# A change to a kernel

A Trainium2 kernel in raw Bass. Each change is traced through the code before it is run; then its result is given, and at the end why.

## The inputs

From the reference program:

~~~python
kernel_name = 'mk_adj_preln_d2_adj_r2_85e8ca'
~~~

The reference program's inputs, by name, type and shape:

~~~text
x: float32 [32, 256, 256]
adj: float32 [32, 256, 256]
L0_gnn_W: float32 [256, 512]
L1_gnn_W1: float32 [512, 256]
L1_gnn_b1: float32 [512]
L1_gnn_gamma: float32 [512]
L1_gnn_beta: float32 [512]
L1_gnn_W2: float32 [256, 512]
L1_gnn_b2: float32 [256]
~~~

## The kernel

This version passes the check below. Parts that the changes do not touch are left out, as marked.

~~~python
from contextlib import ExitStack
import concourse.bass as bass
from concourse import mybir
ALU = mybir.AluOpType
ACT = mybir.ActivationFunctionType
F32 = mybir.dt.float32
F32R = mybir.dt.float32r
P = 128
EPS_LN = 1e-5
EPS_DEG = 1e-6
TINY = 1.1754944e-38
class Graph:
    def __init__(self, round_, off, total):
        self.round, self.off, self.total = round_, off, total
        self.slot, self.slot4 = off % 2, off % 4
        self.last = isinstance(round_, int) and off == total - 1
        self.exists = not isinstance(round_, int) or 0 <= off < total
    def plus(self, n):
        return Graph(self.round, self.off + n, self.total)
    def index(self):
        return self.round * 4 + self.off
    def count(self, per, part=None):
        return self.round * (4 * per) + (per * self.off + (per if part is None else part))
    def dma_count(self):
        return self.round * 32 + 16 * (self.off // 2 + 1)
    def spread_count(self):
        return self.round * 32 + 16 * ((self.off - 1) // 2)
    def x_count(self):
        return self.round * 16 + 16 * (self.off // 4 + 1)
def gnn_two_layers_kernel(nc, x, xT, adjT, WabT, W1T, b1, gamma, beta, W2T, b2, out):
    B, N, F = x.shape
    O2 = WabT.shape[1]
    HID = W1T.shape[1]
    NC, HC = N // P, HID // P
    assert N == F == 2 * P and O2 == 2 * F and HID == 4 * P and B % 2 == 0
# ... lines 36 to 39 left out
    with ExitStack() as ctx:
        def sb(name, shape, dt=F32):
            return ctx.enter_context(nc.sbuf_tensor(name, shape, dt))
        def sem(name):
            return ctx.enter_context(nc.semaphore(name))
# ... lines 45 to 49 left out
        W1T_raw = sb("W1T_raw", [P, NC, HID])
        W2T_raw = sb("W2T_raw", [P, HC, F])
        gamma_s = sb("gamma_s", [P, HC])
        beta_s = sb("beta_s", [P, HC])
        W2g = sb("W2g", [P, HC, F])
        gamma_n, w2_mean = sb("gamma_n", [P, HC]), sb("w2_mean", [P, F])
        W2c = sb("W2c", [P, HC, F])
        Wab_hi, Wab_lo = sb("Wab_hi", [P, NC, O2], F32R), sb("Wab_lo", [P, NC, O2], F32R)
        W1_hi, W1_lo = sb("W1_hi", [P, NC, HID], F32R), sb("W1_lo", [P, NC, HID], F32R)
        W2_hi, W2_lo = sb("W2_hi", [P, HC, F], F32R), sb("W2_lo", [P, HC, F], F32R)
        b1_bc = sb("b1_bc", [P, HID])
        b2_bc = sb("b2_bc", [P, NC, F])
        cb_bc = sb("cb_bc", [P, F])
        x_s = [sb(f"x_s{i}", [P, NC, F]) for i in range(4)]
# ... lines 64 to 69 left out
        rstd1 = [sb(f"rstd1_{i}", [P, NC]) for i in range(2)]
        xT_s = [sb(f"xT_s{i}", [P, NC, N]) for i in range(2)]
        zT = sb("zT", [P, NC, N])
        hT_hi = [sb(f"hT_hi{i}", [P, NC, N], F32R) for i in range(2)]
        hT_lo = [sb(f"hT_lo{i}", [P, NC, N], F32R) for i in range(2)]
        V_hi, V_lo = sb("V_hi", [P, NC, F + 2], F32R), sb("V_lo", [P, NC, F], F32R)
        Q1 = sb("Q1", [P, NC, F])
        deg, rdeg = sb("deg", [P, NC]), sb("rdeg", [P, NC])
        x1 = sb("x1", [P, NC, F])
        stats2, mv2 = sb("stats2", [P, NC, 6]), sb("mv2", [P, NC, 2])
        ve2, nm2, rstd2, nmr2 = (sb(n, [P, NC]) for n in ("ve2", "nm2", "rstd2", "nmr2"))
        h2 = sb("h2", [P, NC, F])
        h2_hi, h2_lo = sb("h2_hi", [P, NC, F], F32R), sb("h2_lo", [P, NC, F], F32R)
# ... lines 83 to 96 left out
        ve_last, rstd_last_s = sb("ve_last", [P, NC]), sb("rstd_last", [P, NC])
        gT_hi, gT_lo = sb("gT_hi", [P, NC, HC, P], F32R), sb("gT_lo", [P, NC, HC, P], F32R)
        q = sb("q", [P, NC, F])
        q_hi, q_lo = sb("q_hi", [P, NC, F], F32R), sb("q_lo", [P, NC, F], F32R)
        y = [sb(f"y{i}", [P, NC, F]) for i in range(2)]
        bank = [ctx.enter_context(nc.psum_tensor(f"bank{i}", [P, 512], F32)) for i in range(8)]
        def chunks(t):
            return t[:, :].rearrange("p (c n) -> p c n", c=NC)
        ps_R = [bank[1], bank[2]]
# ... lines 106 to 112 stand in the diff
        def ps_QV(g):
            return [bank[3], bank[5]] if isinstance(g.round, int) and g.off == 1 else [bank[2], bank[3]]
        def ps_uT(g):
            return chunks(bank[3] if g.last else bank[0])
        def ps_w1(g):
            return [bank[4], bank[2]] if g.last else [bank[5], bank[6]]
        def ps_y(g):
            if not isinstance(g.round, int) or g.off < B - 3:
                return [bank[5][:, 0:F], bank[5][:, F:2 * F]]
            return [bank[i][:, 0:F] for i in ((5, 2), (5, 3), (4, 2))[g.off - (B - 3)]]
        w1_loaded, w2_loaded, rows_loaded, y_last_stored = map(sem, ("w1_loaded", "w2_loaded", "rows_loaded", "y_last_stored"))
        wab_loaded = [sem(f"wab_loaded{i}") for i in range(NC)]
        mean_stored = [sem(f"mean_stored{i}") for i in range(2)]
        mean_spread = [sem(f"mean_spread{i}") for i in range(2)]
        x_loaded = [sem(f"x_loaded{i}") for i in range(4)]
        xT_loaded = [sem(f"xT_loaded{i}") for i in range(2)]
# ... lines 129 to 135 stand in the diff
                 "V_lo_ready stats1_ready mv1_ready uT_lo_ready HT_ready cnt1_ready Be_ready Be_hi_ready Be_lo_ready y_done conv1_ready "
                 "B_lo_ready nmean3_ready var3_ready deg_ready rdeg_ready agg_ready gT_lo_ready x1_ready "
                 "stats2_ready mv2_ready hT_lo_ready A_lo_ready Drec_ready Dn_ready h2_hi_ready qf_ready "
                 "adj_lo_ready w_lo_ready ve1_ready rstd1_ready zT_ready ve3_ready rstd3_ready ve2_ready rstd2_ready "
# ... lines 140 to 146 stand in the diff
         V_lo_ready, stats1_ready, mv1_ready, uT_lo_ready, HT_ready, cnt1_ready, Be_ready, Be_hi_ready, Be_lo_ready, y_done, conv1_ready,
         B_lo_ready, nmean3_ready, var3_ready, deg_ready, rdeg_ready, agg_ready, gT_lo_ready, x1_ready,
         stats2_ready, mv2_ready, hT_lo_ready, A_lo_ready, Drec_ready, Dn_ready, h2_hi_ready, qf_ready,
         adj_lo_ready, w_lo_ready, ve1_ready, rstd1_ready, zT_ready, ve3_ready, rstd3_ready, ve2_ready, rstd2_ready,
         norm2_ready, x1b_ready, h2_lo_ready, q_lo_ready, ypart_ready) = (s[n] for n in names)
        LOOP_FROM, LOOP_ROUNDS = 1, (B - 5) // 4
        def run(eng, step, fill, drain):
            for part in fill:
                part()
# ... lines 156 to 161 left out
        g0, g1, g2, g3, g4 = (Graph(0, k, B) for k in range(5))
# ... lines 163 to 165 left out
        def _(sp):
# ... lines 167 to 178 left out
            def store_means(g):
                sp.wait_ge(mv1_ready, g.count(1))
# ... lines 181 to 189 left out
            def step(b):
                done, far, next_ = b.plus(-1), b.plus(3), b.plus(4)
# ... lines 192 to 197 left out
                if done.exists:
                    store_y(done)
                if next_.exists:
                    store_means(next_)
            def fill():
# ... lines 203 to 212 left out
                load_x(g2)
                sp.dma_start(W1T_raw[:, :, :], W1T.rearrange("(c p) o -> p c o", p=P)).then_inc(w1_loaded, 16)
# ... lines 215 to 219 left out
                load_xT(g2)
                load_adj(g2)
                store_means(g3)
            def drain():
                store_y(z0)
                store_y(z1)
                for c in range(NC):
                    sp.wait_ge(y_last_done, c + 1)
# ... lines 228 to 233 left out
        def _(pool):
            def constants():
                pool.memset(ident[:, :], 0.0).then_inc(const_zeroed, 1)
                pool.memset(ones[:, :], 1.0)
                pool.memset(per_hidden[:, :], 1.0 / HID)
                pool.memset(neg_half[:, :], -0.5)
                pool.memset(neg_one[:, :], -1.0)
                pool.memset(eps_ln[:, :], EPS_LN)
                pool.memset(V_hi[:, :, F:F + 2].bitcast(F32), 1.0)
                pool.memset(B_hi[:, :, N:N + 2].bitcast(F32), 0.0)
                pool.memset(B_lo[:, :, N:N + 2].bitcast(F32), 0.0).then_inc(const_zeroed, 1)
                pool.wait_ge(const_zeroed, 2)
# ... lines 246 to 258 stand in the diff
                pool.tensor_tensor(gamma_n[:, :], gamma_s[:, :], per_hidden[:, 0:HC], ALU.mult).then_inc(w2_scaled, 1)
            def w2_centre(o):
                pool.tensor_tensor(W2c[:, o, :], W2g[:, o, :], w2_mean[:, :], ALU.subtract).then_inc(w2_centred, 1)
            def w2_low():
                pool.wait_ge(w2_hi_ready, 1)
                for o in range(HC):
                    i = pool.tensor_tensor(W2_lo[:, o, :], W2c[:, o, :], W2_hi[:, o, :].bitcast(F32), ALU.subtract)
                i.then_inc(w2_ready, 1)
            def B_low_first():
                pool.wait_ge(Be_lo_ready, 1)
                pool.tensor_tensor(B_lo[:, :, 0:N], HT[:, :, :].bitcast(F32),
                                   Be_lo[:, :].unsqueeze(2).to_broadcast([P, NC, N]), ALU.mult).then_inc(B_lo_ready, NC)
            def q_low(g):
                for c in range(NC):
                    pool.wait_ge(q_hi_ready, g.count(NC, c + 1))
                    pool.tensor_tensor(q_lo[:, c, :], q[:, c, :], q_hi[:, c, :].bitcast(F32),
                                       ALU.subtract).then_inc(q_lo_ready, 1)
            def norm2(g):
                pool.wait_ge(mv2_ready, g.count(1))
                pool.tensor_tensor(ve2[:, :], mv2[:, :, 1], eps_ln[:, :], ALU.add)
                pool.tensor_tensor(nm2[:, :], mv2[:, :, 0], neg_one[:, :], ALU.mult).then_inc(ve2_ready, 1)
# ... lines 280 to 282 left out
                pool.tensor_tensor(nmr2[:, :], nm2[:, :], rstd2[:, :], ALU.mult).then_inc(norm2_ready, 1)
            def adj_low(g):
                pool.wait_ge(adj_hi_ready, g.count(1))
                pool.tensor_tensor(adj_lo[:, :, :], adjT_s[g.slot][:, :, :], adj_hi[:, :, :].bitcast(F32),
                                   ALU.subtract).then_inc(adj_lo_ready, 1)
            def h2_low(g):
                pool.wait_ge(h2_hi_ready, g.count(1))
                pool.tensor_tensor(h2_lo[:, :, :], h2[:, :, :], h2_hi[:, :, :].bitcast(F32),
                                   ALU.subtract).then_inc(h2_lo_ready, 1)
            def rstd_1(g):
                if g.plus(-1).exists:
                    pool.wait_ge(rstd1_ready, g.plus(-1).count(1))
                pool.wait_ge(mv1_ready, g.count(1))
                pool.tensor_tensor(ve1[:, :], mv1[g.slot][:, :, 1], eps_ln[:, :], ALU.add).then_inc(ve1_ready, 1)
                pool.wait_ge(ve1_ready, g.count(1))
                if g.plus(-2).exists:
                    pool.wait_ge(V_lo_ready, g.plus(-2).count(NC))
                pool.tensor_tensor(rstd1[g.slot][:, :], ve1[:, :], neg_half[:, :], ALU.pow).then_inc(rstd1_ready, 1)
# ... lines 301 to 305 left out
            def w_low(g):
                pool.wait_ge(B_hi_ready, g.count(1))
                pool.tensor_tensor(B_lo[:, :, N:N + 1], adjT_s[g.slot][:, :, 0:1],
                                   B_hi[:, :, N:N + 1].bitcast(F32), ALU.subtract).then_inc(w_lo_ready, 1)
# ... lines 310 to 315 left out
            def y_part(g):
                pool.wait_ge(x1b_ready, g.count(1))
                pool.wait_ge(h2_ready, g.count(1))
                pool.tensor_tensor(y[g.slot][:, :, :], y[g.slot][:, :, :], h2[:, :, :],
                                   ALU.add).then_inc(ypart_ready, 1)
            def step(b):
                done, first, ahead, far = b.plus(-1), b.plus(1), b.plus(2), b.plus(3)
                if done.exists:
                    q_low(done)
# ... lines 325 to 330 left out
                if first.exists and done.exists:
                    h2_low(first)
                if b.exists:
                    rstd_3(b)
                if ahead.exists:
                    w_low(ahead)
                if first.exists:
                    x1_b2(first)
                    y_part(first)
            def fill():
                constants()
# ... lines 342 to 352 stand in the diff
                pool.wait_ge(w2_mean_ready, 1)
                pool.wait_ge(h2_lo_ready, 1)
                w2_centre(0)
                w2_centre(1)
                w_low(g1)
                w2_centre(2)
# ... lines 359 to 366 stand in the diff
                rstd_3(g0)
                w_low(g2)
                x1_b2(g1)
                y_part(g1)
            def rstd_last(c):
                pool.wait_ge(mv3_ready, c + 1)
                pool.tensor_tensor(ve_last[:, c:c + 1], mv3[:, c, 1:2], eps_ln[:, c:c + 1], ALU.add).then_inc(ve_last_ready, 1)
                pool.wait_ge(ve_last_ready, c + 1)
                pool.tensor_tensor(rstd_last_s[:, c:c + 1], ve_last[:, c:c + 1], neg_half[:, c:c + 1],
                                   ALU.pow).then_inc(rstd_last_ready, 1)
            def drain():
# ... lines 378 to 382 left out
                y_part(z2)
# ... lines 384 to 387 left out
        def _(act):
            def wab_high(k):
                act.wait_ge(wab_loaded[k], 16)
                act.activation(Wab_hi[:, k, :], WabT_raw[:, k, :], ACT.Copy).then_inc(wab_hi_ready, 1)
            def w1_high():
                act.wait_ge(w1_loaded, 16)
                act.activation(W1_hi[:, :, :], W1T_raw[:, :, :], ACT.Copy).then_inc(w1_hi_ready, 1)
            def mean_copy():
                act.wait_ge(w2_sums_ready, 1)
                act.activation(w2_mean[:, :], ps_mean, ACT.Copy).then_inc(w2_mean_ready, 1)
            def w2_scale():
                for o in range(HC):
                    i = act.activation(W2g[:, o, :], W2T_raw[:, o, :], ACT.Copy, scale=gamma_s[:, o:o + 1])
                i.then_inc(w2g_ready, 1)
            def w2_high():
                act.wait_ge(w2_centred, HC)
                act.activation(W2_hi[:, :, :], W2c[:, :, :], ACT.Copy).then_inc(w2_hi_ready, 1)
            def cb_copy():
                act.wait_ge(cb_summed, 1)
                act.activation(cb_bc[:, :], ps_cb, ACT.Copy).then_inc(cb_ready, 1)
            def V_high(g, c):
                act.wait_ge(rstd1_ready, g.count(1))
                act.wait_ge(QV_ready, g.count(NC, c + 1))
                act.activation(V_hi[:, c, 0:F], ps_QV(g)[c][:, F:2 * F], ACT.Copy,
                               scale=rstd1[g.slot][:, c:c + 1])
            def Q_copy(g, c):
                if isinstance(g.round, int) and g.off == 1:
# ... lines 415 to 420 stand in the diff
            def gT_high(g, c):
                act.wait_ge(gT_ready, g.count(NC, c + 1))
                act.activation(gT_hi[:, c, :, :], ps_gT[c], ACT.Copy).then_inc(gT_hi_ready, 1)
            def uT_high(g):
                act.wait_ge(uT_ready, g.count(1))
                act.activation(uT_hi[:, :, :], ps_uT(g), ACT.Copy).then_inc(uT_hi_ready, 1)
            def q_high(g, c):
                act.wait_ge(qf_ready, g.count(NC, c + 1))
                act.activation(q_hi[:, c, :], q[:, c, :], ACT.Copy).then_inc(q_hi_ready, 1)
            def hT_high(g):
                act.wait_ge(zT_ready, g.count(1))
                act.activation(hT_hi[g.slot][:, :, :], z_T(g)[:, :, :], ACT.Relu).then_inc(hT_hi_ready, 1)
# ... lines 433 to 435 left out
            def adj_high(g):
# ... lines 437 to 439 left out
                act.activation(adj_hi[:, :, :], adjT_s[g.slot][:, :, :], ACT.Copy).then_inc(adj_hi_ready, 1)
            def mean_3(g):
                act.wait_ge(g_ready, g.count(NC))
                act.activation(nmean3[:, :], gsum[:, :], ACT.Copy,
                               scale=-(HID ** -1.5)).then_inc(nmean3_ready, 1)
            def h_2(g):
                act.wait_ge(norm2_ready, g.count(1))
                for c in range(NC):
                    i = act.activation(h2[:, c, :], x1[:, c, :], ACT.Relu, scale=rstd2[:, c:c + 1],
                                       bias=nmr2[:, c:c + 1])
                i.then_inc(h2_ready, 1)
            def h2_high(g):
                act.wait_ge(h2_ready, g.count(1))
                act.activation(h2_hi[:, :, :], h2[:, :, :], ACT.Copy).then_inc(h2_hi_ready, 1)
            def squares_3(g_):
                act.wait_ge(nmean3_ready, g_.count(1))
                for c in range(NC):
                    i = act.activation(squares[:, c, :], g[:, c, :], ACT.Square, scale=HID ** -0.5,
                                       bias=nmean3[:, c:c + 1], accum_out=var3[:, c:c + 1])
                i.then_inc(var3_ready, 1)
            def Be_high(g):
                act.wait_ge(Be_ready, g.count(1))
                act.activation(Be_hi[:, :], Be[:, :], ACT.Copy).then_inc(Be_hi_ready, 1)
            def B_high(g):
# ... lines 464 to 466 left out
                act.activation(B_hi[:, :, N:N + 1], adjT_s[g.slot][:, :, 0:1], ACT.Copy)
                for c in range(NC):
                    i = act.activation(B_hi[:, c, 0:N], HT[:, c, :].bitcast(F32), ACT.Copy, scale=Be[:, c:c + 1])
                i.then_inc(B_hi_ready, 1)
            def B_low(g):
                act.wait_ge(Be_lo_ready, g.count(1))
                for c in range(NC):
                    act.activation(B_lo[:, c, 0:N], HT[:, c, :].bitcast(F32), ACT.Copy,
                                   scale=Be_lo[:, c:c + 1]).then_inc(B_lo_ready, 1)
            def step(b):
                done, first, ahead = b.plus(-1), b.plus(1), b.plus(2)
                if b.exists:
                    uT_high(b)
                if first.exists and done.exists:
                    B_low(first)
                if done.exists:
                    for c in range(NC):
                        q_high(done, c)
# ... lines 485 to 489 left out
            def round_from_adj(b):
                first, ahead = b.plus(1), b.plus(2)
                if ahead.exists:
                    adj_high(ahead)
                if b.exists:
                    for c in range(NC):
                        relu_g(b, c)
                if b.exists:
                    gT_high(b, 0)
                if first.exists:
                    A_high(first, 1)
                if b.exists:
                    gT_high(b, 1)
                    mean_3(b)
                if first.exists:
                    h_2(first)
                if ahead.exists:
                    V_high(ahead, 0)
                    Q_copy(ahead, 0)
                if first.exists:
                    h2_high(first)
                if ahead.exists:
                    Be_high(ahead)
                    V_high(ahead, 1)
                    Q_copy(ahead, 1)
                if b.exists:
                    squares_3(b)
# ... lines 517 to 530 stand in the diff
                adj_high(g1)
                A_high(g0, 0)
                A_high(g0, 1)
                w2_scale()
                mean_copy()
                h_2(g0)
                h2_high(g0)
                V_high(g1, 0)
# ... lines 539 to 551 stand in the diff
                q_high(z0, 0)
                q_high(z0, 1)
                relu_g(z1, 0)
                A_high(z2, 0)
                relu_g(z1, 1)
                A_high(z2, 1)
                gT_high(z1, 0)
                h_2(z2)
                h2_high(z2)
# ... lines 561 to 574 left out
        def _(dve):
            def wab_low(k):
                dve.wait_ge(wab_hi_ready, k + 1)
                dve.tensor_tensor(Wab_lo[:, k, :], WabT_raw[:, k, :], Wab_hi[:, k, :].bitcast(F32),
                                  ALU.subtract).then_inc(wab_ready, 1)
            def low_half(ready, count, out_, whole, hi, lo_ready):
                dve.wait_ge(ready, count)
                dve.tensor_tensor(out_, whole, hi.bitcast(F32), ALU.subtract).then_inc(lo_ready, 1)
            def V_low(g, c):
                dve.wait_ge(QV_copied, g.count(NC, c + 1))
# ... lines 585 to 590 stand in the diff
                                         in1=cb_bc[:, :], op0=ALU.mult, op1=ALU.add).then_inc(qf_ready, 1)
            def conv1(g_, c):
                dve.wait_ge(w1out_ready, g_.count(NC, c + 1))
                dve.scalar_tensor_tensor(out=g[:, c, :], in0=ps_w1(g_)[c][:, :], scalar=Dn[g_.slot4][:, c:c + 1],
                                         in1=b1_bc[:, :], op0=ALU.mult, op1=ALU.add).then_inc(conv1_ready, 1)
            def A_low(g, c):
                dve.wait_ge(A_hi_ready, g.count(NC, c + 1))
                dve.tensor_scalar(D[:, c:c + 1], ps_A[c][:, N:N + 1], TINY, None, ALU.max)
                dve.tensor_tensor(A_lo[g.slot4][:, c, :], ps_A[c][:, 0:N],
                                  A_hi[g.slot4][:, c, :].bitcast(F32), ALU.subtract).then_inc(A_lo_ready, 1)
            def D_rec(g):
                dve.wait_ge(A_lo_ready, g.count(NC))
                dve.reciprocal(Drec[:, :], D[:, :]).then_inc(Drec_ready, 1)
            def D_n(g):
                dve.wait_ge(Drec_ready, g.count(1))
                dve.scalar_tensor_tensor(out=Dn[g.slot4][:, :], in0=D[:, :], scalar=TINY, in1=Drec[:, :],
                                         op0=ALU.is_gt, op1=ALU.mult).then_inc(Dn_ready, 1)
            def hT_low(g):
                dve.wait_ge(hT_hi_ready, g.count(1))
                dve.scalar_tensor_tensor(out=hT_lo[g.slot][:, :, :], in0=z_T(g)[:, :, :], scalar=0.0,
                                         in1=hT_hi[g.slot][:, :, :].bitcast(F32), op0=ALU.max,
                                         op1=ALU.subtract).then_inc(hT_lo_ready, 1)
# ... lines 613 to 616 left out
            def centre_xT(g):
                first_three = isinstance(g.round, int) and g.off < 3
# ... lines 619 to 623 left out
                if g.plus(-1).exists:
                    dve.wait_ge(hT_lo_ready, g.plus(-1).count(1))
                    if not (isinstance(g.round, int) and g.off < 3):
                        dve.wait_ge(V_lo_ready, g.plus(-1).count(NC))
                if first_three:
                    i = dve.tensor_tensor(z_T(g)[:, :, :], xT_s[g.slot][:, :, :],
                                          ps_mean1[g.off].unsqueeze(1).to_broadcast([P, NC, N]), ALU.subtract)
                else:
                    i = dve.tensor_tensor(by_chunk(z_T(g)), by_chunk(xT_s[g.slot]),
                                          node_row(mean_bc[g.slot]).unsqueeze(1).to_broadcast([P, NC, NC, P]), ALU.subtract)
                i.then_inc(zT_ready, 1)
            def stats_1(g):
                if g.plus(-2).exists:
                    dve.wait_ge(rstd1_ready, g.plus(-2).count(1))
                dve.wait_ge(x_loaded[g.slot4], g.x_count())
                for c in range(NC):
                    i = dve.bn_stats(stats1[:, c, :], x_s[g.slot4][:, c, :])
                i.then_inc(stats1_ready, 1)
                dve.wait_ge(stats1_ready, g.count(1))
            def aggr_1(g):
                for c in range(NC):
                    i = dve.bn_aggr(mv1[g.slot][:, c, :], stats1[:, c, :])
                i.then_inc(mv1_ready, 1)
            def degrees(g):
                for c in range(NC):
                    dve.wait_ge(R_ready, g.count(NC, c + 1))
                    i = dve.tensor_scalar(deg[:, c:c + 1], ps_R[c][:, F:F + 1], EPS_DEG, None, ALU.max)
# ... lines 651 to 654 left out
            def aggregate(g):
                dve.wait_ge(rdeg_ready, g.count(1))
                for c in range(NC):
                    i = dve.scalar_tensor_tensor(out=ps_R[c][:, 0:F], in0=ps_R[c][:, 0:F], scalar=rdeg[:, c:c + 1],
                                                 in1=Q1[:, c, :], op0=ALU.mult, op1=ALU.add)
                i.then_inc(agg_ready, 1)
            def residual(g):
# ... lines 662 to 664 left out
                for c in range(NC):
                    i = dve.scalar_tensor_tensor(out=x1[:, c, :], in0=ps_R[c][:, 0:F], scalar=0.0,
# ... lines 667 to 677 left out
            def H_T(g):
                dve.wait_ge(adj_loaded[g.slot], g.dma_count())
                if g.plus(-1).exists:
                    dve.wait_ge(A_ready, g.plus(-1).count(NC))
                for c in range(NC):
                    i = dve.tensor_scalar(HT[:, c, :], adjT_s[g.slot][:, c, :], 0.0, None, ALU.not_equal,
                                          ALU.add, accum_out=cnt[:, c:c + 1])
                i.then_inc(HT_ready, 1)
# ... lines 686 to 696 left out
            def B_low(g):
                dve.wait_ge(Be_lo_ready, g.count(1))
                for c in range(NC):
                    dve.tensor_scalar(B_lo[:, c, 0:N], HT[:, c, :].bitcast(F32), Be_lo[:, c:c + 1], None,
                                      ALU.mult).then_inc(B_lo_ready, 1)
# ... lines 702 to 707 left out
            def final_y(g):
                dve.wait_ge(y_ready, g.count(1))
                dve.wait_ge(ypart_ready, g.count(1))
                for c in range(NC):
                    i = dve.scalar_tensor_tensor(out=y[g.slot][:, c, :], in0=ps_y(g)[c],
                                                 scalar=Dn[g.slot4][:, c:c + 1], in1=y[g.slot][:, c, :],
                                                 op0=ALU.mult, op1=ALU.add)
                i.then_inc(y_done, 1)
            def step(b):
                done, first, ahead, next_ = b.plus(-1), b.plus(1), b.plus(2), b.plus(4)
# ... lines 718 to 723 left out
                if done.exists:
                    dve.wait_ge(rstd3_ready, done.count(1))
                    final_q(done, 0)
                if first.exists:
                    deg_rec(first)
                if done.exists:
                    final_q(done, 1)
# ... lines 731 to 735 left out
                if ahead.exists:
                    hT_low(ahead)
# ... lines 738 to 745 left out
                if ahead.exists:
                    H_T(ahead)
# ... lines 748 to 753 left out
                if done.exists:
                    final_y(done)
# ... lines 756 to 759 left out
                if next_.exists:
                    stats_1(next_)
                if first.exists:
                    D_rec(first)
                if next_.exists:
                    aggr_1(next_)
                if ahead.exists:
                    V_low(ahead, 0)
                if first.exists:
                    D_n(first)
                if ahead.exists:
                    Be_low(ahead)
                    V_low(ahead, 1)
            def fill():
# ... lines 774 to 795 stand in the diff
                residual(g0)
# ... lines 797 to 802 stand in the diff
                aggr_1(g3)
                H_T(g1)
                count_1(g1)
                D_rec(g0)
                B_e(g1)
                h2_low(g0)
                D_n(g0)
                Be_high(g1)
                V_low(g1, 0)
                Be_low(g1)
                V_low(g1, 1)
                B_low(g1)
                uT_low(g0)
                centre_xT(g2)
# ... lines 817 to 822 left out
                hT_low(g2)
# ... lines 824 to 826 left out
                H_T(g2)
# ... lines 828 to 830 left out
                count_1(g2)
                gT_low(g0, 0)
                A_low(g1, 1)
                gT_low(g0, 1)
                B_e(g2)
                stats_1(g4)
                h2_low(g1)
                aggr_1(g4)
                D_rec(g1)
                V_low(g2, 0)
# ... lines 841 to 846 stand in the diff
            def aggr_3(c):
                dve.bn_aggr(mv3[:, c, :], stats3[:, c, :]).then_inc(mv3_ready, 1)
            def final_q_last(c):
                dve.wait_ge(rstd_last_ready, c + 1)
                dve.wait_ge(q_ready, z2.count(NC, c + 1))
                dve.scalar_tensor_tensor(out=q[:, c, :], in0=ps_q[c][:, 0:F], scalar=rstd_last_s[:, c:c + 1],
                                         in1=cb_bc[:, :], op0=ALU.mult, op1=ALU.add).then_inc(qf_ready, 1)
            def q_low(c):
                low_half(q_hi_ready, z2.count(NC, c + 1), q_lo[:, c, :], q[:, c, :], q_hi[:, c, :], q_lo_ready)
            def final_y_last(c):
                dve.wait_ge(y_last_ready, c + 1)
                dve.wait_ge(ypart_ready, z2.count(1))
                dve.scalar_tensor_tensor(out=y[z2.slot][:, c, :], in0=ps_y(z2)[c], scalar=Dn[z2.slot4][:, c:c + 1],
                                         in1=y[z2.slot][:, c, :], op0=ALU.mult, op1=ALU.add).then_inc(y_last_done, 1)
            def drain():
# ... lines 862 to 891 left out
                dve.wait_ge(stats3_ready, 1)
# ... lines 893 to 895 left out
                dve.wait_ge(stats3_ready, 2)
# ... lines 897 to 907 left out
        def _(pe):
            def product(out_, pairs):
                for n, (lhsT, rhs) in enumerate(pairs):
                    i = pe.matmul(out_[:, 0:rhs.shape[-1]], lhsT, rhs, start=n == 0, stop=n == len(pairs) - 1)
                return i
            def three(lhs_hi, lhs_lo, rhs_hi, rhs_lo):
                return [pair for k in range(NC)
                        for pair in ((lhs_hi(k), rhs_hi(k)), (lhs_hi(k), rhs_lo(k)), (lhs_lo(k), rhs_hi(k)))]
            def part(c):
# ... lines 917 to 926 stand in the diff
                for _ in range(n):
                    pe.transpose(bank[7][:, 0:P], ones[:, :], ident[:, :])
            def mean_row(g):
                pe.wait_ge(mv1_ready, g.count(1))
                if g.off == 2:
                    pe.wait_ge(w2_mean_ready, 1)
                for c in range(NC):
                    i = pe.transpose(ps_mean1[g.off][:, part(c)], mv1[g.slot][:, c, 0:1].to_broadcast([P, P]),
                                     ident[:, :])
                i.then_inc(mean1_ready, 1)
            def uT(g):
                pe.wait_ge(h2_lo_ready, g.count(1))
                pe.wait_ge(A_lo_ready, g.count(NC))
                for f in range(NC):
                    i = product(ps_uT(g)[:, f, :], three(
                        lambda k: h2_hi[:, k, part(f)], lambda k: h2_lo[:, k, part(f)],
                        lambda k: A_hi[g.slot4][:, k, :], lambda k: A_lo[g.slot4][:, k, :]))
                i.then_inc(uT_ready, 1)
            def R(g):
                pe.wait_ge(V_lo_ready, g.count(NC))
                pe.wait_ge(adj_lo_ready, g.count(1))
                for c in range(NC):
                    product(ps_R[c], three(
                        lambda k: adj_hi[:, k, part(c)], lambda k: adj_lo[:, k, part(c)],
                        lambda k: V_hi[:, k, :], lambda k: V_lo[:, k, :])).then_inc(R_ready, 1)
# ... lines 952 to 959 stand in the diff
                    if c == 0:
                        if e == 0:
                            pe.wait_ge(w_lo_ready, g.count(1))
                        pe.wait_ge(B_lo_ready, g.count(NC, e + 1))
                    i = pe.matmul(ps_A[c][:, 0:N + 2], HT[:, e, part(c)], B_lo[:, e, :], start=False, stop=e == NC - 1)
                i.then_inc(A_ready, 1)
# ... lines 966 to 972 stand in the diff
                            pe.wait_ge(zT_ready, g2.count(1))
                        elif g.last:
                            pe.wait_ge(y_done, z0.count(1))
                        else:
                            pe.wait_ge(qf_ready, g.plus(-1).count(NC))
                    product(ps_w1(g)[c], three(
                        lambda f: uT_hi[:, f, part(c)], lambda f: uT_lo[:, f, part(c)],
                        lambda f: W1_hi[:, f, :], lambda f: W1_lo[:, f, :])).then_inc(w1out_ready, 1)
            def y_out(g):
# ... lines 982 to 984 left out
                for c in range(NC):
                    i = product(ps_y(g)[c], three(
                        lambda k: A_hi[g.slot4][:, k, part(c)], lambda k: A_lo[g.slot4][:, k, part(c)],
                        lambda k: q_hi[:, k, :], lambda k: q_lo[:, k, :]))
                i.then_inc(y_ready, 1)
            def g_transposed(g_, c):
# ... lines 991 to 993 left out
                for o in range(HC):
                    i = pe.transpose(ps_gT[c][:, o, :], g[:, c, part(o)], ident[:, :])
                i.then_inc(gT_ready, 1)
            def y_half(g, k):
                pe.wait_ge(q_lo_ready, g.count(NC, k + 1))
                for c in range(NC):
                    pairs = [(A_hi[g.slot4][:, k, part(c)], q_hi[:, k, :]), (A_hi[g.slot4][:, k, part(c)], q_lo[:, k, :]),
                             (A_lo[g.slot4][:, k, part(c)], q_hi[:, k, :])]
                    for n, (lhsT, rhs) in enumerate(pairs):
                        i = pe.matmul(ps_y(g)[c], lhsT, rhs, start=k == 0 and n == 0, stop=k == 1 and n == 2)
                    if k == 1 and g.last:
                        i.then_inc(y_last_ready, 1)
                if k == 1 and not g.last:
# ... lines 1007 to 1020 stand in the diff
                        pe.wait_ge(w2_ready, 1)
                    if g.plus(1).exists:
                        pe.wait_ge(A_lo_ready, g.plus(1).count(NC))
                    else:
                        pe.wait_ge(qf_ready, z1.count(NC))
                pe.wait_ge(gT_lo_ready, g.count(NC, c + 1))
                product(ps_q[c], [
                    pair for o in range(HC) for pair in (
                        (gT_hi[:, c, o, :], W2_hi[:, o, :]), (gT_hi[:, c, o, :], W2_lo[:, o, :]),
                        (gT_lo[:, c, o, :], W2_hi[:, o, :]))]).then_inc(q_ready, 1)
            def round_from_R(b):
                done, first, ahead = b.plus(-1), b.plus(1), b.plus(2)
                if first.exists:
                    R(first)
                    A(first, 0)
                if b.exists:
                    hidden(b)
                if first.exists:
                    A(first, 1)
                if done.exists:
                    y_out(done)
# ... lines 1042 to 1047 stand in the diff
                    for c in range(NC):
                        q_raw(b, c)
            def step(b):
                uT(b)
                round_from_R(b)
            def fill():
                pe.wait_ge(const_ready, 1)
# ... lines 1055 to 1061 stand in the diff
                A(g0, 1)
# ... lines 1063 to 1069 stand in the diff
                uT(z1)
                R(z2)
                A(z2, 0)
                hidden(z1)
                A(z2, 1)
                pe.wait_ge(conv1_ready, z1.count(NC, 1))
                pe.wait_ge(x1_ready, z2.count(1))
                y_half(z0, 0)
                g_transposed(z1, 0)
# ... lines 1079 to 1093 left out
def kernel(x, adj, L0_gnn_W, L1_gnn_W1, L1_gnn_b1, L1_gnn_gamma, L1_gnn_beta, L1_gnn_W2, L1_gnn_b2):
# ... lines 1095 to 1098 left out
    F = x.shape[2]
    W = np.asarray(L0_gnn_W)
    arrays = {
# ... lines 1102 to 1104 left out
        "WabT": np.ascontiguousarray(W.reshape(W.shape[0], 2, F).transpose(2, 1, 0).reshape(F, -1)),
# ... lines 1106 to 1119 left out
~~~

## The check

Each version is built for the chip and then run in the instruction-level simulator with its race detector on. The run must end, and the outputs must be finite and agree with the reference within bounds. A version can fail by a data race, a semaphore race, a deadlock, NaN or inf, wrong values, a read of memory that it has not written, or a refusal by the build. The simulator fills memory that was never written with NaN and refuses most reads of bytes that still belong to an earlier tile. The race detector takes semaphore waits and drains, with what follows from them, as order. Queue order serves between TensorE's matmuls and transposes, except in the row-tile case below; on another engine it does not order a compute instruction's write after an earlier compute instruction's read, whatever the distance. It also counts as data races, when nothing orders them, two engines on one PSUM bank and 32-partition quadrant, reads included; two matmuls from different row tiles of one tiling mode into one bank and quadrant; and two Pool instructions in which different Q7 cores both read or both write the same 16 partitions, the cores being counted from each operand's start partition. A wait on an engine's compute instruction covers its earlier compute instructions. Most reads of SBUF or PSUM bytes last written under another tensor's name are refused, padding included.

## Change 1, to the kernel above

~~~diff
--- before.py
+++ after.py
@@ -106,7 +106,8 @@
         ps_A = [bank[4], bank[7]]
         ps_gT = [bank[c][:, :].rearrange("p (o n) -> p o n", o=HC) for c in (0, 1)]
         ps_q = [bank[7], bank[6]]
-        ps_mean, ps_cb = bank[6][:, 0:F], bank[7][:, 0:F]
+        ps_mean, ps_cb = bank[6][:, 0:F], bank[5][:, 0:F]
+        ps_V_first, ps_Q_first = [bank[2], bank[3]], [bank[5], bank[6]]
         ps_mean1 = [bank[i][:, 0:N] for i in (6, 0, 6)]
         def z_T(g):
             return zT if isinstance(g.round, int) and g.off < 3 else chunks(bank[3])
@@ -129,7 +130,7 @@
         adj_loaded = [sem(f"adj_loaded{i}") for i in range(2)]
         y_stored = [sem(f"y_stored{i}") for i in range(2)]
         names = ("const_zeroed const_ready "
-                 "wab_hi_ready wab_ready w1_hi_ready w1_ready w2_scaled w2_sums_ready w2_centred cb_summed cb_ready w2_mean_ready w2g_ready stats3_ready mv3_ready ve_last_ready rstd_last_ready y_last_ready y_last_done w2_hi_ready w2_ready "
+                 "wab_hi_ready wab_ready w1_hi_ready w1_ready w2_scaled w2_sums_ready w2_centred cb_summed cb_ready w2_mean_ready w2g_ready stats3_ready mv3_ready ve_last_ready rstd_last_ready V_first_ready V_first_hi_ready y_last_ready y_last_done w2_hi_ready w2_ready "
                  "mean1_ready QV_ready R_ready A_ready uT_ready w1out_ready gT_ready q_ready y_ready "
                  "adj_hi_ready QV_copied uT_hi_ready B_hi_ready g_ready hT_hi_ready gT_hi_ready A_hi_ready "
                  "h2_ready q_hi_ready "
@@ -140,7 +141,7 @@
                  "norm2_ready x1b_ready h2_lo_ready q_lo_ready ypart_ready").split()
         s = {n: sem(n) for n in names}
         (const_zeroed, const_ready,
-         wab_hi_ready, wab_ready, w1_hi_ready, w1_ready, w2_scaled, w2_sums_ready, w2_centred, cb_summed, cb_ready, w2_mean_ready, w2g_ready, stats3_ready, mv3_ready, ve_last_ready, rstd_last_ready, y_last_ready, y_last_done, w2_hi_ready, w2_ready,
+         wab_hi_ready, wab_ready, w1_hi_ready, w1_ready, w2_scaled, w2_sums_ready, w2_centred, cb_summed, cb_ready, w2_mean_ready, w2g_ready, stats3_ready, mv3_ready, ve_last_ready, rstd_last_ready, V_first_ready, V_first_hi_ready, y_last_ready, y_last_done, w2_hi_ready, w2_ready,
          mean1_ready, QV_ready, R_ready, A_ready, uT_ready, w1out_ready, gT_ready, q_ready, y_ready,
          adj_hi_ready, QV_copied, uT_hi_ready, B_hi_ready, g_ready, hT_hi_ready, gT_hi_ready, A_hi_ready,
          h2_ready, q_hi_ready,
@@ -246,13 +247,12 @@
                 pool.affine_select(out=ident[:, :], in_=ident[:, :], compare_op=ALU.not_equal, fill=1.0,
                                    base=0, pattern=[[-1, P]], channel_multiplier=1).then_inc(const_ready, 1)
                 pool.wait_ge(const_ready, 1)
-            def w1_low():
+            def w1_low(k):
                 pool.wait_ge(w1_hi_ready, 1)
-                for k in range(NC):
-                    for o in range(2):
-                        cols = slice(o * F, (o + 1) * F)
-                        i = pool.tensor_tensor(W1_lo[:, k, cols], W1T_raw[:, k, cols], W1_hi[:, k, cols].bitcast(F32),
-                                               ALU.subtract)
+                for o in range(2):
+                    cols = slice(o * F, (o + 1) * F)
+                    i = pool.tensor_tensor(W1_lo[:, k, cols], W1T_raw[:, k, cols], W1_hi[:, k, cols].bitcast(F32),
+                                           ALU.subtract)
                 i.then_inc(w1_ready, 1)
             def gamma_mean():
                 pool.wait_ge(w2_loaded, 48)
@@ -342,11 +342,12 @@
                 rstd_1(g0)
                 adj_low(g0)
                 rstd_1(g1)
-                gamma_mean()
                 B_low_first()
                 w_low(g0)
-                w1_low()
+                gamma_mean()
+                w1_low(0)
                 norm2(g0)
+                w1_low(1)
                 adj_low(g1)
                 rstd_1(g2)
                 pool.wait_ge(w2g_ready, 1)
@@ -359,8 +360,8 @@
                 w2_centre(3)
                 pool.wait_ge(rows_loaded, 16 * (1 + NC))
                 x1_b2(g0)
+                y_part(g0)
                 w2_low()
-                y_part(g0)
                 norm2(g1)
                 rstd_1(g3)
                 adj_low(g2)
@@ -415,6 +416,15 @@
                     act.wait_ge(agg_ready, g0.count(1))
                 act.activation(Q1[:, c, :], ps_QV(g)[c][:, 0:F], ACT.Copy,
                                scale=rstd1[g.slot][:, c:c + 1]).then_inc(QV_copied, 1)
+            def V_high_first(c):
+                act.wait_ge(rstd1_ready, 1)
+                act.wait_ge(V_first_ready, c + 1)
+                act.activation(V_hi[:, c, 0:F], ps_V_first[c][:, 0:F], ACT.Copy,
+                               scale=rstd1[0][:, c:c + 1]).then_inc(V_first_hi_ready, 1)
+            def Q_copy_first(c):
+                act.wait_ge(QV_ready, c + 1)
+                act.activation(Q1[:, c, :], ps_Q_first[c][:, 0:F], ACT.Copy,
+                               scale=rstd1[0][:, c:c + 1]).then_inc(QV_copied, 1)
             def A_high(g, c):
                 act.wait_ge(A_ready, g.count(NC, c + 1))
                 act.activation(A_hi[g.slot4][:, c, :], ps_A[c][:, 0:N], ACT.Copy).then_inc(A_hi_ready, 1)
@@ -517,14 +527,14 @@
                 if ahead.exists:
                     B_high(ahead)
             def fill():
+                wab_high(0)
                 hT_high(g0)
-                wab_high(0)
                 wab_high(1)
                 adj_high(g0)
-                V_high(g0, 0)
-                Q_copy(g0, 0)
-                V_high(g0, 1)
-                Q_copy(g0, 1)
+                V_high_first(0)
+                V_high_first(1)
+                Q_copy_first(0)
+                Q_copy_first(1)
                 B_high(g0)
                 hT_high(g1)
                 w1_high()
@@ -539,13 +549,13 @@
                 Q_copy(g1, 0)
                 V_high(g1, 1)
                 Q_copy(g1, 1)
-                cb_copy()
                 B_high(g1)
                 uT_high(g0)
                 hT_high(g2)
                 w2_high()
                 A_high(g1, 0)
                 round_from_adj(g0)
+                cb_copy()
             def drain():
                 uT_high(z1)
                 B_low(z2)
@@ -585,6 +595,11 @@
                 dve.scalar_tensor_tensor(out=V_lo[:, c, :], in0=ps_QV(g)[c][:, F:2 * F],
                                          scalar=rstd1[g.slot][:, c:c + 1], in1=V_hi[:, c, 0:F].bitcast(F32),
                                          op0=ALU.mult, op1=ALU.subtract).then_inc(V_lo_ready, 1)
+            def V_low_first(c):
+                dve.wait_ge(V_first_hi_ready, c + 1)
+                dve.scalar_tensor_tensor(out=V_lo[:, c, :], in0=ps_V_first[c][:, 0:F], scalar=rstd1[0][:, c:c + 1],
+                                         in1=V_hi[:, c, 0:F].bitcast(F32), op0=ALU.mult,
+                                         op1=ALU.subtract).then_inc(V_lo_ready, 1)
             def final_q(g, c):
                 dve.wait_ge(q_ready, g.count(NC, c + 1))
                 dve.scalar_tensor_tensor(out=q[:, c, :], in0=ps_q[c][:, 0:F], scalar=rstd3[:, c:c + 1],
@@ -774,22 +789,19 @@
                 stats_1(g0)
                 aggr_1(g0)
                 centre_xT(g0)
+                wab_low(0)
                 hT_low(g0)
-                wab_low(0)
                 wab_low(1)
                 stats_1(g1)
+                H_T(g0)
                 aggr_1(g1)
-                H_T(g0)
+                V_low_first(0)
                 count_1(g0)
+                V_low_first(1)
                 B_e(g0)
                 Be_high(g0)
                 Be_low(g0)
-                V_low(g0, 0)
-                V_low(g0, 1)
                 centre_xT(g1)
-                stats_1(g2)
-                hT_low(g1)
-                aggr_1(g2)
                 degrees(g0)
                 deg_rec(g0)
                 aggregate(g0)
@@ -797,6 +809,9 @@
                 stats_2(g0)
                 dve.wait_ge(stats2_ready, 1)
                 aggr_2(g0)
+                hT_low(g1)
+                stats_1(g2)
+                aggr_1(g2)
                 A_low(g0, 0)
                 A_low(g0, 1)
                 stats_1(g3)
@@ -841,6 +856,7 @@
                 D_n(g1)
                 Be_low(g2)
                 V_low(g2, 1)
+                dve.wait_ge(cb_ready, 1)
             def stats_3(c):
                 dve.wait_ge(g_ready, z2.count(NC, c + 1))
                 dve.bn_stats(stats3[:, c, :], g[:, c, :]).then_inc(stats3_ready, 1)
@@ -917,10 +933,10 @@
                 return slice(c * P, (c + 1) * P)
             def w2_sums():
                 pe.wait_ge(w2_scaled, 1)
+                pe.wait_ge(QV_copied, g0.count(NC))
                 product(ps_mean, [(gamma_n[:, o:o + 1].to_broadcast([P, P]), W2T_raw[:, o, :])
                                   for o in range(HC)]).then_inc(w2_sums_ready, 1)
             def cb_sum():
-                pe.wait_ge(A_lo_ready, g0.count(NC))
                 product(ps_cb, [(beta_s[:, o:o + 1].to_broadcast([P, P]), W2T_raw[:, o, :])
                                 for o in range(HC)]).then_inc(cb_summed, 1)
             def warm_up(n):
@@ -952,8 +968,6 @@
             def A(g, c):
                 if c == 0:
                     pe.wait_ge(B_hi_ready, g.count(1))
-                elif isinstance(g.round, int) and g.off == 1:
-                    pe.wait_ge(cb_ready, 1)
                 for e in range(NC):
                     pe.matmul(ps_A[c][:, 0:N + 2], HT[:, e, part(c)], B_hi[:, e, :], start=e == 0, stop=False)
                 for e in range(NC):
@@ -966,7 +980,9 @@
             def hidden(g):
                 pe.wait_ge(uT_lo_ready, g.count(1))
                 if not g.plus(-1).exists:
-                    pe.wait_ge(w1_ready, 1)
+                    pe.wait_ge(w1_ready, NC)
+                elif isinstance(g.round, int) and g.off == 1:
+                    pe.wait_ge(cb_ready, 1)
                 for c in range(NC):
                     if c == 1:
                         if not g.plus(-1).exists:
@@ -1007,14 +1023,28 @@
                     i.then_inc(y_ready, 1)
             def QV(g):
                 pe.wait_ge(hT_lo_ready, g.count(1))
-                if not g.plus(-1).exists:
-                    pe.wait_ge(wab_ready, NC)
-                if g.plus(-1).exists and not (isinstance(g.round, int) and g.off == 1):
+                if isinstance(g.round, int) and g.off == 1:
+                    pe.wait_ge(QV_copied, g0.count(NC))
+                else:
                     pe.wait_ge(x1_ready, g.plus(-1).count(1))
                 for c in range(NC):
                     product(ps_QV(g)[c], three(
                         lambda f: hT_hi[g.slot][:, f, part(c)], lambda f: hT_lo[g.slot][:, f, part(c)],
                         lambda f: Wab_hi[:, f, :], lambda f: Wab_lo[:, f, :])).then_inc(QV_ready, 1)
+            def QV_first():
+                pe.wait_ge(hT_lo_ready, 1)
+                hi, lo = hT_hi[0], hT_lo[0]
+                for half, ps in ((slice(F, 2 * F), ps_V_first), (slice(0, F), ps_Q_first)):
+                    for f in range(NC):
+                        if half.start == F:
+                            pe.wait_ge(wab_ready, f + 1)
+                        for c in range(NC):
+                            pe.matmul(ps[c][:, 0:F], hi[:, f, part(c)], Wab_hi[:, f, half], start=f == 0, stop=False)
+                            pe.matmul(ps[c][:, 0:F], hi[:, f, part(c)], Wab_lo[:, f, half], start=False, stop=False)
+                            i = pe.matmul(ps[c][:, 0:F], lo[:, f, part(c)], Wab_hi[:, f, half], start=False,
+                                          stop=f == NC - 1)
+                            if f == NC - 1:
+                                i.then_inc(V_first_ready if half.start == F else QV_ready, 1)
             def q_raw(g, c):
                 if c == 0:
                     if not g.plus(-1).exists:
@@ -1042,6 +1072,8 @@
                 if b.exists:
                     for c in range(NC):
                         g_transposed(b, c)
+                        if c == 0 and not done.exists:
+                            cb_sum()
                 if ahead.exists:
                     QV(ahead)
                 if b.exists:
@@ -1055,7 +1087,7 @@
                 warm_up(12)
                 mean_row(g0)
                 warm_up(22)
-                QV(g0)
+                QV_first()
                 mean_row(g1)
                 R(g0)
                 A(g0, 0)
@@ -1063,7 +1095,6 @@
                 w2_sums()
                 QV(g1)
                 mean_row(g2)
-                cb_sum()
                 uT(g0)
                 round_from_R(g0)
             def drain():
~~~

### Trace

1. The diff, in order.
- `ps_cb` moves from bank 7 to bank 5. `ps_V_first` (banks 2, 3) and `ps_Q_first` (banks 5, 6) are new.
- Semaphores `V_first_ready` and `V_first_hi_ready` are added to both lists.
- `w1_low(k)` now increments `w1_ready` once per k.
- Pool fill: `gamma_mean`, `w1_low(0)` and `w1_low(1)` are reordered, and `y_part(g0)` goes before `w2_low`.
- ACT: `V_high_first` and `Q_copy_first` are new, `wab_high(0)` goes first, and `cb_copy` goes after `round_from_adj(g0)`.
- DVE: `V_low_first` is new. `wab_low(0)` and `H_T(g0)` move earlier. `hT_low(g1)`, `stats_1(g2)` and `aggr_1(g2)` move after `aggr_2(g0)`. A wait on `cb_ready` ends the fill.
- PE: `w2_sums` gains a `QV_copied` wait and `cb_sum` loses its `A_lo_ready` wait. The code of the `cb_ready` wait moves from `A` to `hidden`, `w1_ready` is awaited to NC, `QV_first` is new, and `cb_sum` moves into `round_from_R(g0)`.

2. `QV_first`, accumulation. The V half runs f=0: c=0 on bank 2, c=1 on bank 3; then f=1 the same. Each bank sees `start=f == 0` first, but is the third matmul at f=0 harmless? It has `start=False`, and only the first product at f=0 starts. By the Trainium skill's PSUM page, first_mm clears bits only in its own bank, and the interleaved groups have separate banks. `V_first_ready` reaches 1 after bank 2 is complete and 2 after bank 3. The Q half on banks 5 and 6 raises `QV_ready` to 1 and 2. Both halves are 256 columns wide, which fits a bank. Closed.

3. Bank users around it.
- Bank 6 held `ps_mean1[0]`, read by `centre_xT(g0)`. `QV_first` waits `hT_lo_ready` 1, which follows zT_ready and hT_hi_ready. Ordered.
- R(g0) writes banks 1 and 2 after `V_lo_ready` 2. `V_low_first(1)` follows `V_first_hi_ready` 2, so both ACT and DVE reads of banks 2 and 3 are over.
- w2_sums writes bank 6 after `QV_copied` 2, which is `Q_copy_first(1)`.
- QV(g1) writes banks 3 and 5; its `QV_copied` wait covers bank 5, and R(g0)'s wait covers bank 3.

4. Counts. V_high(g1,0) waits `QV_ready` ≥ 2+1 = 3; the first graph gives 2, so the third comes from QV(g1). V_low(g1,0) waits `QV_copied` 3, also consistent. `w1_ready` reaches 2 after two calls and the printed wait asks NC = 2.

5. `cb_sum` in bank 5. It runs only when b=g0, since done=Graph(0,-1) does not exist; in the loop and for g1 done exists. Hidden(g0) c=0 used bank 5, read by conv1(g0,0). Is that read over? The waits of `g_transposed` are left out; it transposes g, which ACT's relu_g produces from conv1's result, so its read of g needs conv1(g0,0) finished. The next PE writer of bank 5 is hidden(g1), which waits `uT_lo_ready` for g1, and DVE raises that only after its own `cb_ready` wait at the end of its fill. QV(g2) uses banks 2 and 3, and q_raw(g0) uses 7 and 6. `beta_s` and `W2T_raw` were covered by `w2_scaled`, awaited earlier on PE.

6. Removed `A_lo_ready` wait. It protected bank 7 for cb. The next writer of bank 7 is A(g1,1), behind uT(g0), which has its own `pe.wait_ge(A_lo_ready, g.count(NC))`. Closed.

7. Deadlock around `cb_ready`. DVE waits for it after V_low(g2,1). ACT reaches `cb_copy` after round_from_adj(g0), whose inputs from DVE include conv1(g0) and the work behind V and B of g2, issued by DVE before that wait. PE reaches cb_sum before hidden(g1). No cycle appears.

8. Pool order. B_low_first needs Be_low(g0), which needs only rstd_1(g0) through V_low_first. w_low(g0) needs B_high(g0), behind Q_copy_first. gamma_mean then feeds w2_sums. w1_low(0) needs w1_high, behind hT_high(g1), fed by centre_xT(g1), which DVE issues before degrees(g0). norm2(g0) needs R(g0), which needs nothing from w1_low. No cycle.

9. DVE reorder and the single buffer `stats1`. `stats_1(g)` writes `stats1[:, c, :]` and `aggr_1(g)` reads it. The closing `dve.wait_ge(stats1_ready, g.count(1))` orders only the bn_stats write before the bn_aggr read. The reverse direction, the next bn_stats write after the previous bn_aggr read, needs some other wait.
- g0 to g1: centre_xT(g0) lies between and uses `ps_mean1[0]`, produced by mean_row(g0) after `mv1_ready` 1; hT_low(g0) also waits `hT_hi_ready`, downstream of it. Ordered.
- g1 to g2: `dve.wait_ge(stats2_ready, 1)` comes after aggr_1(g1) and before the new place of stats_1(g2). A wait on an engine's compute instruction covers its earlier compute instructions. Ordered.
- g2 to g3: formerly aggr_1(g2) stood before degrees(g0) and the same `stats2_ready` wait, which covered it. Now the order is stats_2(g0), the wait, aggr_2(g0), hT_low(g1), stats_1(g2), aggr_1(g2), A_low(g0,0), A_low(g0,1), stats_1(g3).

10. Is there another wait that covers aggr_1(g2) before stats_1(g3)? This needs one implying `mv1_ready` 3 or a later DVE increment.
- A_low(g0,c) waits `A_hi_ready` 1 and 2. Those come from ACT A_high(g0,c), from PE A(g0,c), from B_hi, w_lo and B_lo of g0. ACT's earlier work is hT_high(g1), w1_high and adj_high(g1). None needs aggr_1(g2).
- stats_1(g3) waits `rstd1_ready` for g1, value 2. Pool rstd_1(g1) comes long before rstd_1(g2), which is the one that waits `mv1_ready` 3.
- stats_1(g3) also waits `x_loaded[3]`. The load's lines are left out, but it is the first load of slot 3, and g2's means are not stored through SP since g2 uses `ps_mean1[2]`. No printed reason ties it to `mv1_ready` 3.
- A_low's own increments of `A_lo_ready` are not awaited by DVE there; D_rec(g0) waits them later, after stats_1(g3).
So nothing orders bn_aggr's read of `stats1` before bn_stats(g3)'s write. The check states that queue order on an engine other than TensorE does not order a write after an earlier read, whatever the distance.

11. Remaining stats: stats_1(g4) follows aggr_1(g3) with many waits between, among them D_rec(g0)'s `A_lo_ready` and D_n's `Drec_ready`, the latter raised after aggr_1(g3). Ordered. mv1[0] rewritten by aggr_1(g2): readers rstd_1(g0) and mean_row(g0) are over. y_part(g0) before w2_low needs h_2(g0) only.

12. Weighing: banks, counts and the queue cycle hold. The one fault is the lost cover between aggr_1(g2) and stats_1(g3) on `stats1`, present on every schedule because it rests on missing order. The values would probably still be right, and the race detector is expected to report first. The forecast is a data race in SBUF on VectorE; the residual doubt is the left-out load of x for g3.

Verdict before the run: it fails with a data race (chance of passing: 7 in 100).

### Result

The version failed with a data race.

~~~text
RaceCondition: Single-core race (core 0)
READ(Q1) without proper synchronization with prior op WRITE(Q1) which is Activation instruction #7, but this READ is only synchronized with Activation instructions through #6.
Prior Instruction I-753 : ACT Activation wait:S[QV_ready]>=1 out=[dt.float32@Q1_set:[[512, 128], [1, 256]]] in=[dt.float32@bank5_set:[[512, 128], [1, 256]], 0, dt.float32@rstd1_0_set:[[2, 128], [1, 1]], 0] func=ActivationFunctionType.Copy  update:S[QV_copied]++1
Current Instruction I-1461 : DVE TensorScalarPtr wait:S[rdeg_ready]>=1 out=[dt.float32@bank1_set:[[512, 128], [1, 256]]] in=[dt.float32@bank1_set:[[512, 128], [1, 256]], dt.float32@rdeg_set:[[2, 128], [1, 1]], dt.float32@Q1_set:[[512, 128], [1, 256]]] op0=AluOpType.mult reverse0=False op1=AluOpType.add reverse1=False apply_transpose=False is_tensor_scalar_addr=False is_scalar_tensor_tensor=True is_tensor_tensor_scan=False negate_second_output=False 
~~~

## Trying a fix

The message has aggregate(g0) on DVE read `Q1` while ordered only through Activation #6. In ACT's fill, #5 and #6 are `V_high_first` and #7 is `Q_copy_first(0)`, which writes `Q1` from bank 5. The old `V_low(g0, c)` made DVE wait on `QV_copied`. Its replacement `V_low_first` waits only on `V_first_hi_ready`, and `rdeg_ready` follows R(g0), which needs no Q copy. A repair can supply `QV_copied` at 2 before `aggregate(g0)`; there both copies are covered, while V_low_first need not wait for the Q half. Steps 9 and 10 name a second gap: `aggr_1(g2)` now follows the `stats2_ready` wait, so `stats_1(g3)` may overwrite `stats1` under its read. A wait for `mv1_ready` at 3 supplies that order.

~~~diff
--- before.py
+++ after.py
@@ -805,4 +805,5 @@
                 degrees(g0)
                 deg_rec(g0)
+                dve.wait_ge(QV_copied, g0.count(NC))
                 aggregate(g0)
                 residual(g0)
@@ -815,4 +816,5 @@
                 A_low(g0, 0)
                 A_low(g0, 1)
+                dve.wait_ge(mv1_ready, g2.count(1))
                 stats_1(g3)
                 aggr_1(g3)
~~~

`QV_copied` reaches 2 from `Q_copy_first`, which needs PE's Q half, `rstd1_ready` and the work ahead of it in ACT's fill, none of which needs `aggregate(g0)`, so the new DVE wait closes no cycle. `mv1_ready` reaches 3 by DVE's own earlier `aggr_1(g2)`, so the second wait is always met and orders the `stats1` overwrite. No buffer or increment changes. Pool's rewrite of `rstd1[0]` stays behind the Q copies through `B_hi_ready`. The remaining risk is a further hidden race through left-out lines. Chance of passing: 86 in 100.

The patched version passed the check.

The run confirms that both waits build and finish without a race or deadlock; the patched version was not run on a chip. The patch cures the `Q1` fault. The patched version was not run without the `stats1` hunk, so no run shows its need. Waiting for c + 1 inside `aggregate` would also serve.

## Why change 1 failed

The deciding rule is the check's: the race detector takes semaphore waits and drains, with what follows from them, as order, so a read of another engine's result must come after the write through such an order. Before the change `V_low(g0, c)` ran `dve.wait_ge(QV_copied, g.count(NC, c + 1))`, which covered both writes of `Q1` for everything later on DVE. The Trainium skill's big-picture page says that engines synchronize only through semaphores and that unsynchronized access to the same memory is a real hazard, so a chip could read a stale `Q1`; whether its timing would expose this is not run.

The trace in hindsight. The forecast of a data race was right. Its cause was not the one reported: step 9 and step 10 blamed `stats1`, while the message names `Q1`. Step 12, "The one fault", is false: `aggregate(g0)` reads `Q1` unordered, earlier in the DVE fill. Step 4 counted `QV_copied` for g1 but never asked what else had relied on DVE's removed g0 wait. Step 8, "needs only rstd_1(g0) through V_low_first", is false: `V_high_first` also waits `V_first_ready`, from PE. Step 11, "needs h_2(g0) only", is false as well: `y_part` also waits `x1b_ready`. The `stats1` doubt is likely a real second fault. The failing run stopped before it could show, and the patched version mended both at once. Step 5 and step 10 lean on left-out lines.

To carry over. When a wait is removed, moved or replaced by one on a different semaphore, list every later read or write, on that engine or another, that the old wait also covered, not only the helper's own operands, and see that some other order still covers each; here `aggregate` reading `Q1`.
